# Eight-batch conditioned attention and gated feed-forward block with layer normalisation

A Trainium2 kernel in raw Bass, and a series of changes to it. Each change is traced through the code, then its result is given.

Each engine runs a prologue and then an unrolled loop `for n in range(LAST)` over 164 units: `NU` = 128 attention units, 16 per batch, with the feed-forward steps starting at unit 28 and batches overlapping. In a unit the tensor engine runs scores, maxima and at most one scheduled job, which goes through the shared bank `ps_j`. The scalar engine takes exponentials, tanh and high-part copies, the vector engine reduces maxima, scales results and gathers statistics, and gpsimd forms low parts and updates `xr`. The sync queue moves tensors between DRAM and SBUF. Beyond the order within a queue, everything is ordered by counting semaphores, where each awaited number stands for a fixed prefix of a producer's instructions.

## The inputs

The reference program's inputs, by name, type and shape:

~~~text
x: float32 [8, 512, 256]
cond_256: float32 [8, 64]
L0_cond_attn_gamma_w: float32 [256, 64]
L0_cond_attn_beta_w: float32 [256, 64]
L0_cond_W_q: float32 [256, 256]
L0_cond_W_k: float32 [256, 256]
L0_cond_W_v: float32 [256, 256]
L0_cond_W_o: float32 [256, 256]
L0_cond_attn_alpha_w: float32 [256, 64]
L0_cond_ffn_gamma_w: float32 [256, 64]
L0_cond_ffn_beta_w: float32 [256, 64]
L0_cond_gate_w: float32 [1024, 256]
L0_cond_hidden_w: float32 [1024, 256]
L0_cond_out_w: float32 [256, 1024]
L0_cond_out_b: float32 [256]
L0_cond_ffn_alpha_w: float32 [256, 64]
L1_cond_weight: float32 [256]
L1_cond_bias: float32 [256]
L1_cond_lin_w: float32 [256, 64]
L1_cond_lin_b: float32 [256]
~~~

## The kernel

This version passes the check below. Parts that the changes do not touch are left out, as marked.

~~~python
from contextlib import ExitStack
import concourse.bass as bass
from concourse import mybir
F32 = mybir.dt.float32
F32R = mybir.dt.float32r
ALU = mybir.AluOpType
ACT = mybir.ActivationFunctionType
AX = mybir.AxisListType
P = 128
B = 8
T = 512
D = 256
KC = D // P
TT = T // P
NH = 16
DH = D // NH
HG = 4
NG = NH // HG
DT = 64
HID = 4 * D
JC = HID // P
EPS_RMS = 1e-6
EPS_LN = 1e-5
SCALE = (NH / D) ** 0.5
UNITS = NG * TT
NU = B * UNITS
DS = T * NH // 2 // P
HT = T // 2
PIECES = 12
PIECE_AT = 2
GH_AT = 28
LAG = 2
NE = 2 * B * JC
LAST = GH_AT + LAG + NE + 6
SCHEDULE = (("MT", 1, 0), ("TR", 1, 1), ("FT", 1, -2), ("Q", 0, 1), ("K", 0, 1), ("MT", 2, 0), ("WO", 0, -1),
            ("WO", 1, -1), ("MT", 3, 0), ("FT", 0, -1), ("V", 0, 1), ("Q", 1, 1), ("K", 1, 1), ("MT", 0, 1),
            ("V", 1, 1), ("TR", 0, 2))
PRO = [("COEF", 0, 0), ("TR", 0, 0), ("TR", 1, 0), ("Q", 0, 0), ("K", 0, 0), ("Q", 1, 0), ("K", 1, 0), ("V", 0, 0),
       ("V", 1, 0), ("TAB", 0, 0), ("MT", 0, 0), ("TR", 0, 1)]
def job_at(n):
    kind, i, d = SCHEDULE[n % UNITS]
    b = n // UNITS + d
    return (kind, i, b) if n >= 0 and 0 <= b < B else None
JOBS = PRO + [job_at(n) for n in range(LAST) if job_at(n)]
JOB_NO = {job: no + 1 for no, job in enumerate(JOBS)}
def f_evac_at(hf):
    return GH_AT + LAG + JC * (hf + 1)
SC = sorted([(f_evac_at(hf), 0, ("F", hf)) for hf in range(2 * B)]
            + [(n + 1, 1, job_at(n)) for n in range(LAST) if job_at(n) and job_at(n)[0] == "WO"])
SC_NO = {what: no + 1 for no, (_, _, what) in enumerate(SC)}
def build(nc, dram):
    with ExitStack() as ctx:
        def sb(name, shape, dt=F32):
            return ctx.enter_context(nc.sbuf_tensor(name, shape, dt))
        def ps(name, shape):
            return ctx.enter_context(nc.psum_tensor(name, shape, F32))
        def sem(name):
            return ctx.enter_context(nc.semaphore(name))
        gh_hi = sb("gh_hi", [P, KC, 2, HID], F32R)
        gh_lo = sb("gh_lo", [P, KC, 2, HID], F32R)
        ow_hi = sb("ow_hi", [P, JC, D], F32R)
        ow_lo = sb("ow_lo", [P, JC, D], F32R)
        w_hi = sb("w_hi", [P, KC, 3, D], F32R)
        w_lo = sb("w_lo", [P, KC, 3, D], F32R)
        wo_hi = sb("wo_hi", [P, KC, D], F32R)
        wo_lo = sb("wo_lo", [P, KC, D], F32R)
        ident = sb("ident", [P, P])
        coef = sb("coef", [P, 4, KC, B])
        cond = sb("cond", [DT + 1, B])
# ... lines 70 to 122 left out
        stack_d = nc.dram_tensor("stack_scratch", (2, 2, HG, P * T), F32, kind="Internal").ap()
        o_d = nc.dram_tensor("out_scratch", (2, 2, P, T), F32, kind="Internal").ap()
        tab_d = nc.dram_tensor("table_scratch", (4, B, D), F32, kind="Internal").ap()
        r_d = nc.dram_tensor("reciprocal_scratch", (2, P * DS), F32, kind="Internal").ap()
        xa_in = sem("xa_in"); small_in = sem("small_in"); table_w_in = sem("table_w_in"); rows_in = sem("rows_in")
        wqk_in = sem("wqk_in"); wvo_in = sem("wvo_in"); w2_in = sem("w2_in"); w2_r = sem("w2_r")
        consts = sem("consts"); pad_written = sem("pad_written")
        w_hi_r = sem("w_hi_r"); w_lo_r = sem("w_lo_r"); coef_r = sem("coef_r")
        tab_c = sem("tab_c"); tab_p = sem("tab_p"); tab_w = sem("tab_w")
        tab_a_in = sem("tab_a_in"); tab_b_in = sem("tab_b_in")
        piece_in = [sem(f"piece_in{s}") for s in range(4)]; piece_hi = sem("piece_hi"); piece_lo = sem("piece_lo")
        eps_r = sem("eps_r")
        sq1 = sem("sq1"); rstd1_r = sem("rstd1_r"); xhat_r = sem("xhat_r")
        n_hi_r = sem("n_hi_r"); yn_r = sem("yn_r"); n_lo_r = sem("n_lo_r")
        qk_hi_r = sem("qk_hi_r"); qk_lo_r = sem("qk_lo_r"); v_st_r = sem("v_st_r"); v_c = sem("v_c")
        scr_w = [sem(f"scr_w{s}") for s in range(2)]; stack_in = [sem(f"stack_in{g}") for g in range(NG)]
        mx_full = sem("mx_full"); mx_red = sem("mx_red"); m_hi_r = sem("m_hi_r"); m_lo_r = sem("m_lo_r"); m_in = sem("m_in")
        s_full = sem("s_full"); p_r = sem("p_r"); av_done = sem("av_done")
        o_r = sem("o_r"); o_w = sem("o_w"); den_in = sem("den_in"); oc_in = sem("oc_in")
        rec_r = sem("rec_r"); rec_w = sem("rec_w"); rec_in = sem("rec_in")
        omul_r = sem("omul_r"); ohi_r = sem("ohi_r"); olo_r = sem("olo_r")
        job_full = sem("job_full"); sc_r = sem("sc_r"); x_add = sem("x_add")
        xr_in = [[sem(f"xr_in{h}{u}") for u in range(2)] for h in range(2)]
        sq2 = sem("sq2"); rstd2_r = sem("rstd2_r"); fx_r = sem("fx_r"); bias_r = sem("bias_r")
        n2_hi_r = sem("n2_hi_r"); yf_r = sem("yf_r"); n2_lo_r = sem("n2_lo_r")
        gh_full = sem("gh_full"); t_r = sem("t_r"); s_r = sem("s_r"); y_r = sem("y_r")
        a_hi_r = sem("a_hi_r"); a_lo_r = sem("a_lo_r"); f_done = sem("f_done")
        stat_r = sem("stat_r"); mv_r = sem("mv_r"); centre_r = sem("centre_r"); rstd3_r = sem("rstd3_r")
        z_r = sem("z_r"); out_w = [[sem(f"out_w{h}{u}") for u in range(2)] for h in range(2)]
        def max_pair(mp):
            return (ps_m, ps_s)[mp % 2] if mp < 2 * JC else ps_m
        def gh_bank(e):
            if e < NU - GH_AT:
                return ps_g[:]
            return (ps_g[:], ps_s[:, 0], ps_m[:, 0])[e % 3]
        def gh_bank_user(e):
            if e < NU - GH_AT:
                return e - 1
            before = [d for d in range(e) if (0 if d < NU - GH_AT else d % 3) == e % 3]
            return before[-1] if before else None
        block = ctx.enter_context(nc.Block())
        @block.sync
        def _(sp):
            sp.dma_start(xa[:], dram["x"][0]).then_inc(xa_in, 16)
            sp.dma_start(cond[0:DT, :], dram["cond"]).then_inc(small_in, 16)
            for i, name in enumerate(("gamma1", "beta1", "gamma2", "beta2")):
                sp.dma_start(ada_w[0:DT, i, :], dram[name]).then_inc(small_in, 16)
            for i, name in ((4, "out_b"), (5, "l1_w"), (6, "l1_b")):
                sp.dma_start(tab_rows[:, i, :], dram[name].partition_broadcast(B)).then_inc(rows_in, 16)
            sp.dma_start(w2[:], dram["l1_w"].partition_broadcast(P)).then_inc(w2_in, 16)
            sp.wait_ge(consts, 5)
            for c in range(2):
                for i, pad in enumerate((o_c, d_c)):
                    rows = stack_d[i, c].rearrange("j (r t n) -> (j r) t n", t=4, n=T)
                    sp.dma_start(rows[:, 3, :], pad[:]).then_inc(pad_written, 16)
            sp.wait_ge(xhat_r, TT)
            sp.dma_start(xa[:], dram["x"][1]).then_inc(xa_in, 16)
            sp.wait_ge(pad_written, 64)
            def stack_write(b, q):
                i, c, u = q % 2, q // 2, q % 2
                sp.wait_ge(qk_lo_r, 4 * b + q + 1)
                if b > 0:
                    for g in (2 * c, 2 * c + 1):
                        sp.wait_ge(stack_in[g], 32 * b)
                rows = stack_d[i, c].rearrange("j (r t n) -> (j r) t n", t=4, n=T)
                for t, src in enumerate(((qk_hi, qk_lo, qk_hi), (qk_hi, qk_hi, qk_lo))[i]):
                    sp.dma_start(rows[:, t, :], src[:, u, :].bitcast(F32)).then_inc(scr_w[u], 16)
            def stack_read(b, g):
# ... lines 191 to 193 left out
                if b > 0:
                    sp.wait_ge(s_full, 2 * (UNITS * (b - 1) + TT * (g + 1)))
                for i, dst in enumerate((qs, ks)):
                    src = stack_d[i, c, 2 * (g % 2):2 * (g % 2) + 2].rearrange("j (r n) -> r j n", n=T)
                    sp.dma_start(dst[:, g].bitcast(F32), src).then_inc(stack_in[g], 16)
# ... lines 199 to 212 left out
            def o_read(b, c):
# ... lines 214 to 219 left out
                rows = o_d[c].rearrange("g (i k d) n -> k (g i) d n", i=HG, k=2)
                sp.dma_start(o_c[:], rows[0]).then_inc(oc_in, 16)
            def rec_write(b, c):
                k = 2 * b + c
                sp.wait_ge(rec_r, k + 1)
                if b > 0:
                    sp.wait_ge(rec_in, 16 * (k - 1))
                sp.dma_start(r_d[c].rearrange("(p n) -> p n", n=DS), d_s[:]).then_inc(rec_w, 16)
# ... lines 228 to 244 left out
            def load_xa(b):
                sp.wait_ge(xhat_r, TT * b)
                sp.dma_start(xa[:], dram["x"][b]).then_inc(xa_in, 16)
# ... lines 248 to 253 left out
            def load_tab_a(b):
                if b > 0:
                    sp.wait_ge(bias_r, 2 * b)
                sp.dma_start(tab_a[:], tab_d[0:2, b, :].partition_broadcast(P)).then_inc(tab_a_in, 16)
            def load_tab_b(b):
                if b > 0:
                    sp.wait_ge(z_r, 8 * b)
                sp.dma_start(tab_b[:], tab_d[2:4, b, :].partition_broadcast(P)).then_inc(tab_b_in, 16)
            def store(b, h):
                sp.wait_ge(z_r, 4 * (2 * b + h + 1))
                sp.dma_start(dram["out"][b][:, 2 * h:2 * h + 2, :], xr[:, b % 2, 2 * h:2 * h + 2]).then_inc(out_w[h][b % 2], 16)
# ... lines 265 to 277 left out
            def unit(n):
                b, u = n // UNITS, n % UNITS
                def at(k, d):
                    return u == k and 0 <= b + d < B
                if PIECE_AT <= n < PIECE_AT + PIECES - 4:
                    load_piece(n - PIECE_AT + 4)
                if at(0, 0) and b > 0:
                    stack_read(b, 3)
                if at(0, -1):
                    o_write(b - 1, 3)
                if at(1, -1):
                    o_read(b - 1, 1)
                if at(1, 0):
                    max_rows(b, 1)
                if at(2, -3):
                    store(b - 3, 1)
                if at(2, -2):
                    load_tab_b(b - 2)
                if at(3, -1):
                    rec_write(b - 1, 1)
                    rec_read(b - 1, 1)
                    load_xr(b - 1, 1)
                if at(4, 1):
                    stack_write(b + 1, 0)
                if at(4, 0):
                    o_write(b, 0)
                if at(5, 1):
                    stack_write(b + 1, 1)
                if at(6, 0):
                    max_rows(b, 2)
                if at(6, 1):
                    stack_read(b + 1, 0)
                if at(8, 1):
                    stack_read(b + 1, 1)
                if at(8, 0):
                    o_write(b, 1)
                if at(9, 0):
                    o_read(b, 0)
                    max_rows(b, 3)
                if at(11, 0):
                    rec_write(b, 0)
                    rec_read(b, 0)
                if at(12, 1):
                    stack_write(b + 1, 2)
                if at(12, -2):
                    store(b - 2, 0)
                if at(12, 0):
                    o_write(b, 2)
                if at(13, 1):
                    stack_write(b + 1, 3)
                if at(13, 0):
                    load_xr(b, 0)
                if at(14, 1):
                    max_rows(b + 1, 0)
                    stack_read(b + 1, 2)
                if at(15, 3):
                    load_xa(b + 3)
                if at(15, 0):
                    load_tab_a(b)
            for n in range(LAST):
                unit(n)
            for h in range(2):
                for u in range(2):
                    sp.wait_ge(out_w[h][u], 16 * (B // 2))
        @block.gpsimd
        def _(pool):
            for i, name in ((4, "alpha1"), (5, "alpha2"), (6, "lin_w")):
                pool.dma_start(ada_w[0:DT, i, :], dram[name]).then_inc(table_w_in, 16)
            pool.dma_start(ada_w[DT:DT + 1, 6, :], dram["lin_b"].rearrange("(a n) -> a n", a=1)).then_inc(table_w_in, 16)
            for n, (ap, value) in enumerate(((ident[:], 0.0), (minus_half[:], -0.5), (cond[DT:DT + 1, :], 1.0), (o_c[:], 0.0),
                                             (d_c[:], 1.0))):
                pool.memset(ap, value).then_inc(consts, 1)
                pool.wait_ge(consts, n + 1)
            pool.affine_select(out=ident[:], in_=ident[:], compare_op=ALU.not_equal, fill=1.0, base=0,
                               pattern=[[-1, P]], channel_multiplier=1).then_inc(consts, 1)
            pool.wait_ge(consts, 6)
            roots = [0]
            def root(out, var, eps, made):
                roots[0] += 1
                pool.tensor_scalar(out, var, eps, None, ALU.add).then_inc(eps_r, 1)
                pool.wait_ge(eps_r, roots[0])
                pool.tensor_tensor(out, out, minus_half[:, 0:out.shape[1]], ALU.pow).then_inc(made, 1)
            def root1(b):
                pool.wait_ge(sq1, TT * (b + 1))
                if b > 1:
                    pool.wait_ge(xhat_r, TT * (b - 1))
                root(rstd1[:, b % 2], ss1[:, b % 2], EPS_RMS, rstd1_r)
            def n_low(b, k):
                pool.wait_ge(yn_r, 2 * b + k + 1)
                if b > 0:
                    pool.wait_ge(job_full, JOB_NO["V", 1, b - 1])
                pool.tensor_tensor(n_lo[:, k, :], y_n[:, k, :], n_hi[:, k, :].bitcast(F32), ALU.subtract)\
                    .then_inc(n_lo_r, 1)
            def v_copy(b, g):
                pool.wait_ge(v_st_r, 2 * (b + 1))
                if b > 0:
                    pool.wait_ge(av_done, UNITS * (b - 1) + TT * (g + 1))
                pool.tensor_copy(v[:, g, :, :, 0:DH], v_st[:, :, g * HG * DH:(g + 1) * HG * DH]
                                 .rearrange("p t (i d) -> p t i d", d=DH)).then_inc(v_c, 1)
            def piece_low(w):
                pool.wait_ge(piece_hi, w + 1)
                if w < 8:
                    h, k, i = w // 4, w // 2 % 2, w % 2
                    hi, lo = gh_hi[:, k, i, T * h:T * h + T], gh_lo[:, k, i, T * h:T * h + T]
                else:
                    rows = slice(2 * (w - 8), 2 * (w - 8) + 2)
                    hi, lo = (a[:, rows].rearrange("p j n -> p (j n)") for a in (ow_hi, ow_lo))
                pool.tensor_tensor(lo, piece[:, w % 4], hi.bitcast(F32), ALU.subtract).then_inc(piece_lo, 1)
            def a_low(e):
                pool.wait_ge(a_hi_r, e + 1)
                if e >= 4:
                    pool.wait_ge(f_done, e - 3)
                pool.tensor_tensor(a_lo[:, e % 4, :], act_y[:, e % 3, :], a_hi[:, e % 4, :].bitcast(F32), ALU.subtract)\
                    .then_inc(a_lo_r, 1)
            def o_norm(b, c):
                k = 2 * b + c
                pool.wait_ge(oc_in, 16 * (k + 1))
                pool.wait_ge(rec_in, 16 * (k + 1))
                pool.tensor_tensor(o_c[:], o_c[:], d_c[:], ALU.mult).then_inc(omul_r, 1)
            def o_low(b, c):
                pool.wait_ge(ohi_r, 2 * b + c + 1)
                pool.tensor_tensor(on_lo[:, c, :], o_c[:], on_hi[:, c, :].bitcast(F32), ALU.subtract).then_inc(olo_r, 1)
            def add_to_x(what):
                b, h = (what[1] // 2, what[1] % 2) if what[0] == "F" else (what[2], what[1])
                pool.wait_ge(sc_r, SC_NO[what])
                if what[0] == "WO":
                    pool.wait_ge(xr_in[h][b % 2], 16 * (b // 2 + 1))
                else:
                    pool.wait_ge(bias_r, 2 * b + h + 1)
                xs = xr[:, b % 2, 2 * h:2 * h + 2]
                pool.tensor_tensor(xs, xs, sc[:], ALU.add).then_inc(x_add, 1)
# ... lines 409 to 418 left out
            def add_bias(b, h):
                hf = 2 * b + h
                pool.wait_ge(fx_r, 2 * (hf + 1))
                pool.wait_ge(tab_a_in, 16 * (b + 1))
                xs = xr[:, b % 2, 2 * h:2 * h + 2]
                pool.tensor_tensor(xs, xs, tab_a[:, 1:2, :].broadcast_to([P, 2, D]), ALU.add).then_inc(bias_r, 1)
# ... lines 425 to 430 left out
            def moments(b, h):
                hf = 2 * b + h
                pool.wait_ge(mv_r, 2 * (hf + 1))
                pool.tensor_scalar(centre[:], mv[:, :, 0], -1.0, None, ALU.mult).then_inc(centre_r, 1)
                root(rstd3[:], mv[:, :, 1], EPS_LN, rstd3_r)
            def normalise(b, h):
                hf = 2 * b + h
                pool.wait_ge(centre_r, hf + 1)
                pool.wait_ge(rstd3_r, hf + 1)
                for t in range(2):
                    xs = xr[:, b % 2, 2 * h + t]
                    pool.tensor_scalar(xs, xs, centre[:, t:t + 1], rstd3[:, t:t + 1], ALU.add, ALU.mult).then_inc(z_r, 1)
            def weigh(b, h):
                hf = 2 * b + h
# ... lines 445 to 452 left out
            root1(0)
            pool.memset(v[:, :, :, :, DH:32], 1.0).then_inc(consts, 1)
            for k in range(KC):
                n_low(0, k)
# ... lines 457 to 467 left out
            def unit(n):
                b, u = n // UNITS, n % UNITS
                e = n - GH_AT - 1
                def at(k, d):
                    return u == k and 0 <= b + d < B
                if at(0, -3):
                    moments(b - 3, 1)
                    normalise(b - 3, 1)
                if at(1, -3):
                    weigh(b - 3, 1)
                if at(4, -1):
                    o_norm(b - 1, 1)
                if at(9, -1):
                    norm2(b - 1, 0)
                if at(10, -2):
                    moments(b - 2, 0)
                    normalise(b - 2, 0)
                if at(10, 2):
                    root1(b + 2)
                if at(12, -1):
                    norm2(b - 1, 1)
                if at(13, 0):
                    o_norm(b, 0)
                if 0 <= e < NE:
                    a_low(e)
                if PIECE_AT <= n < PIECE_AT + PIECES:
                    piece_low(n - PIECE_AT)
                if at(0, 1):
                    n_low(b + 1, 0)
                if at(1, 0) and b > 0:
                    v_copy(b, 3)
                if at(2, 1):
                    n_low(b + 1, 1)
                if at(3, -2):
                    n2_low(b - 2, 1)
                if at(5, -1):
                    o_low(b - 1, 1)
                if at(6, -2):
                    add_to_x(("F", 2 * (b - 2)))
                if at(7, -1):
                    add_to_x(("WO", 0, b - 1))
                if at(8, -1):
                    add_to_x(("WO", 1, b - 1))
                if at(9, -1):
                    add_bias(b - 1, 0)
                if at(10, -1):
                    n2_low(b - 1, 0)
                if at(11, -2):
                    weigh(b - 2, 0)
                if at(13, -1):
                    add_bias(b - 1, 1)
                if at(14, 0):
                    o_low(b, 0)
                if at(14, -2):
                    add_to_x(("F", 2 * (b - 2) + 1))
                if at(15, 1):
                    for g in range(NG - 1):
                        v_copy(b + 1, g)
            for n in range(LAST):
                unit(n)
        @block.scalar
        def _(act):
            for i, (name, arrived) in enumerate((("wq", wqk_in), ("wk", wqk_in), ("wv", wvo_in), ("wo", wvo_in))):
                act.dma_start(w_raw[:, :, i, :], dram[name].rearrange("(k p) n -> p k n", p=P)).then_inc(arrived, 16)
            squared = [0]
            def square(x, out, made):
                squared[0] += 1
                if squared[0] > 1:
                    act.wait_ge(sq1, sum_sq[0])
                    act.wait_ge(sq2, sum_sq[1])
                act.activation(junk[:], x, ACT.Square, scale=1.0 / DH, accum_out=out).then_inc(made, 1)
                sum_sq[0 if made is sq1 else 1] += 1
            sum_sq = [0, 0]
            def square1(b, t):
                if t == 0:
                    act.wait_ge(xa_in, 16 * (b + 1))
# ... lines 544 to 552 left out
            def norm1(b, t):
# ... lines 554 to 556 left out
                act.activation(nx[:, :, t, :], xa[:, t, :].rearrange("p (k n) -> p k n", k=KC), ACT.Copy,
                               scale=rstd1[:, b % 2, t:t + 1]).then_inc(xhat_r, 1)
            def y_copy(b, k, bank):
                act.wait_ge(job_full, JOB_NO["TR", k, b])
                act.activation(n_hi[:, k, :], bank, ACT.Identity, scale=coef[:, 0, k, b:b + 1], bias=coef[:, 1, k, b:b + 1])\
                    .then_inc(n_hi_r, 1)
# ... lines 563 to 570 left out
            def v_evac(b, w, bank):
                act.wait_ge(job_full, JOB_NO["V", w, b])
                if b > 0:
                    act.wait_ge(v_c, NG * b)
                act.activation(v_st[:, 2 * w:2 * w + 2].rearrange("p t n -> p (t n)"), bank, ACT.Copy).then_inc(v_st_r, 1)
            def max_high(b, g):
                n = NG * b + g
                act.wait_ge(job_full, JOB_NO["MT", g, b])
                if n > 0:
                    act.wait_ge(m_in, 64 * n)
                act.activation(m_hl[:, 0, :], ps_j[0:2 * HG * 2, 0:P], ACT.Copy, scale=-1.0).then_inc(m_hi_r, 1)
            def yf_copy(b, h):
                hf = 2 * b + h
                act.wait_ge(job_full, JOB_NO["FT", h, b])
                if hf > 1:
                    act.wait_ge(gh_full, JC * (hf - 1))
                for k in range(KC):
                    src = ps_j[:, k * HT:(k + 1) * HT]
                    act.activation(n2_hi[:, h, k, :], src, ACT.Identity, scale=coef[:, 2, k, b:b + 1],
                                   bias=coef[:, 3, k, b:b + 1]).then_inc(n2_hi_r, 1)
                    act.activation(y_f[:, k, :], src, ACT.Identity, scale=coef[:, 2, k, b:b + 1],
                                   bias=coef[:, 3, k, b:b + 1]).then_inc(yf_r, 1)
            def exps(n, h):
                act.wait_ge(s_full, 2 * n + h + 1)
                if n == 0 and h == 0:
                    act.wait_ge(w_lo_r, 3)
                if n == 1 and h == 0:
                    act.wait_ge(job_full, JOB_NO["TAB", 0, 0])
                if n > 1 and h == 0:
                    act.wait_ge(av_done, n - 1)
                act.activation(prob[:, n % 2, 2 * h:2 * h + 2, :], ps_s[:], ACT.Exp, scale=SCALE).then_inc(p_r, 1)
            def o_evac(b, g):
                n = NG * b + g
                act.wait_ge(av_done, TT * (n + 1))
                if n > 0:
                    act.wait_ge(o_w, 16 * n)
                act.activation(o_raw[:], ps_o[:], ACT.Copy).then_inc(o_r, 1)
            def o_high(b, c):
                act.wait_ge(omul_r, 2 * b + c + 1)
                if b > 0:
                    act.wait_ge(job_full, JOB_NO["WO", 1, b - 1])
                act.activation(on_hi[:, c, :], o_c[:], ACT.Copy).then_inc(ohi_r, 1)
            def tanh(e):
                act.wait_ge(gh_full, e + 1)
                if e >= 2:
                    act.wait_ge(y_r, e - 1)
                act.activation(gate_t[:, e % 2, :], gh_bank(e)[:, 0:HT], ACT.Tanh, scale=0.5).then_inc(t_r, 1)
            def a_high(e):
                act.wait_ge(y_r, e + 1)
                if e >= 4:
                    act.wait_ge(f_done, e - 3)
                act.activation(a_hi[:, e % 4, :], act_y[:, e % 3, :], ACT.Copy).then_inc(a_hi_r, 1)
            def piece_high(w):
                act.wait_ge(piece_in[w % 4], 16 * (w // 4 + 1))
# ... lines 625 to 629 left out
                act.activation(hi, piece[:, w % 4], ACT.Copy).then_inc(piece_hi, 1)
            def evac(job):
                kind, i, b = job
                if kind == "TR":
                    y_copy(b, i, ps_j[:])
                elif kind in "QK":
                    qk_high(b, 2 * i + "QK".index(kind), ps_j[:])
                elif kind == "V":
                    v_evac(b, i, ps_j[:])
                elif kind == "MT":
                    max_high(b, i)
                elif kind == "FT":
                    yf_copy(b, i)
            for t in range(TT):
                square1(0, t)
            for i, arrived in ((0, wqk_in), (2, wvo_in)):
                act.wait_ge(arrived, 32)
                for dst, src in ((w_hi[:, :, 0:2], w_raw[:, :, 0:2]),) if i == 0 else \
                        ((w_hi[:, :, 2], w_raw[:, :, 2]), (wo_hi[:], w_raw[:, :, 3])):
                    act.activation(dst, src, ACT.Copy).then_inc(w_hi_r, 1)
# ... lines 650 to 653 left out
            y_copy(0, 1, ps_g[:])
            for q, bank in enumerate((ps_s[:, 0], ps_s[:, 1], ps_m[:, 0], ps_m[:, 1])):
                qk_high(0, q, bank)
            v_evac(0, 0, ps_f[:].rearrange("p t n -> p (t n)"))
# ... lines 658 to 660 left out
            act.wait_ge(job_full, JOB_NO["TAB", 0, 0])
            act.wait_ge(rows_in, 48)
            act.activation(tab_rows[:, 0], ps_g[0:B, 0:D], ACT.Copy).then_inc(tab_c, 1)
            act.activation(tab_rows[:, 1], ps_g[0:B, D:2 * D], ACT.Copy).then_inc(tab_c, 1)
            act.activation(tab_rows[:, 2], ps_g[0:B, D:2 * D], ACT.Copy, scale=0.5).then_inc(tab_c, 1)
            act.activation(tab_rows[:, 3], ps_o[0:B, 0:D], ACT.Tanh).then_inc(tab_c, 1)
            for t in range(TT):
                norm1(1, t)
            max_high(0, 0)
            act.wait_ge(pad_written, 64)
            def unit(n):
                b, u = n // UNITS, n % UNITS
                e = n - GH_AT
                def at(k, d):
                    return u == k and 0 <= b + d < B
                if n < NU:
                    exps(n, 0)
                if u == 0 and 0 < n <= NU:
                    o_evac(b - 1, 3)
                elif u % TT == 0 and 0 < n < NU:
                    o_evac(b, u // TT - 1)
                if 0 <= e - 1 < NE:
                    a_high(e - 1)
                if n == 0:
                    evac(("TR", 0, 1))
                elif job_at(n - 1):
                    evac(job_at(n - 1))
                if at(5, -1):
                    o_high(b - 1, 1)
                if at(14, 0):
                    o_high(b, 0)
                if n < NU:
                    exps(n, 1)
                if 0 <= e < NE:
                    tanh(e)
                if PIECE_AT <= n < PIECE_AT + PIECES:
                    piece_high(n - PIECE_AT)
                if 4 <= u < 8 and 0 <= b + 2 < B:
                    square1(b + 2, u - 4)
                if 11 <= u < 15 and 0 <= b + 2 < B:
                    norm1(b + 2, u - 11)
                if at(8, -1):
                    square2(b - 1, 0, 0)
                    square2(b - 1, 0, 1)
                if at(9, -1):
                    square2(b - 1, 1, 0)
                if at(10, -1):
                    square2(b - 1, 1, 1)
            for n in range(LAST):
                unit(n)
        @block.vector
        def _(dve):
            def w_low(n, low, high, src):
                dve.wait_ge(w_hi_r, n)
                dve.tensor_tensor(low, src, high.bitcast(F32), ALU.subtract).then_inc(w_lo_r, 1)
            def qk_low(b, q, bank):
                u = q % 2
                dve.wait_ge(qk_hi_r, 4 * b + q + 1)
                dve.tensor_tensor(qk_lo[:, u, :], bank, qk_hi[:, u, :].bitcast(F32), ALU.subtract).then_inc(qk_lo_r, 1)
            def max_low(b, g):
                n = NG * b + g
                dve.wait_ge(m_hi_r, n + 1)
                dve.scalar_tensor_tensor(out=m_hl[:, 1, :], in0=ps_j[0:2 * HG * 2, 0:P], scalar=-1.0,
                                         in1=m_hl[:, 0, :].bitcast(F32), op0=ALU.mult, op1=ALU.subtract)\
                   .then_inc(m_lo_r, 1)
            def reduce_max(mp):
                n, h = mp // 2, mp % 2
                group, qt = n // TT, n % TT
                dve.wait_ge(mx_full, mp + 1)
                if qt == 0 and h == 0 and group >= 2:
                    dve.wait_ge(job_full, JOB_NO["MT", (group - 2) % NG, (group - 2) // NG])
                dve.tensor_reduce(mx[:, group % 2, :, h, qt], max_pair(mp)[:], AX.X, ALU.max).then_inc(mx_red, 1)
            def scale(what):
                no = SC_NO[what]
                if no > 1:
                    dve.wait_ge(x_add, no - 1)
                if what[0] == "F":
                    hf = what[1]
                    dve.wait_ge(f_done, JC * (hf + 1))
                    dve.wait_ge(tab_b_in, 16 * (hf // 2 + 1))
                    dve.tensor_tensor(sc[:], ps_f[:], tab_b[:, 0:1, :].broadcast_to([P, 2, D]), ALU.mult).then_inc(sc_r, 1)
                else:
                    dve.wait_ge(job_full, JOB_NO[what])
                    dve.wait_ge(tab_a_in, 16 * (what[2] + 1))
                    dve.tensor_tensor(sc[:], ps_j[:].rearrange("p (t n) -> p t n", t=2),
                                      tab_a[:, 0:1, :].broadcast_to([P, 2, D]), ALU.mult).then_inc(sc_r, 1)
            def o_recip(b, c):
                dve.wait_ge(den_in, 16 * (2 * b + c + 1))
                dve.reciprocal(d_s[:], d_s[:]).then_inc(rec_r, 1)
            def statistics(b, h):
                hf = 2 * b + h
                dve.wait_ge(x_add, SC_NO["F", hf])
                if hf > 0:
                    dve.wait_ge(rstd3_r, hf)
                for t in range(2):
                    dve.bn_stats(st[:, t, :], xr[:, b % 2, 2 * h + t]).then_inc(stat_r, 1)
                for t in range(2):
                    dve.wait_ge(stat_r, 2 * hf + t + 1)
                    dve.bn_aggr(mv[:, t, :], st[:, t, :]).then_inc(mv_r, 1)
            def gate(e):
                bank = gh_bank(e)
# ... lines 762 to 765 left out
                if e >= 3:
                    dve.wait_ge(a_lo_r, e - 2)
                dve.tensor_tensor(act_y[:, e % 3, :], bank[:, HT:T], gate_t[:, e % 2, :], ALU.mult).then_inc(y_r, 1)
            dve.wait_ge(rstd1_r, 1)
# ... lines 770 to 773 left out
            w_low(2, w_lo[:, :, 2], w_hi[:, :, 2], w_raw[:, :, 2])
            w_low(3, wo_lo[:], wo_hi[:], w_raw[:, :, 3])
            for q, bank in enumerate((ps_s[:, 0], ps_s[:, 1], ps_m[:, 0], ps_m[:, 1])):
                qk_low(0, q, bank)
            for mp in range(2 * JC):
                reduce_max(mp)
                if mp == 10:
                    max_low(0, 0)
            def unit(n):
                b, u = n // UNITS, n % UNITS
                e = n - GH_AT
                def at(k, d):
                    return u == k and 0 <= b + d < B
                if n + JC < NU:
                    reduce_max(2 * (n + JC))
                if at(6, -2):
                    scale(("F", 2 * (b - 2)))
                if at(14, -2):
                    scale(("F", 2 * (b - 2) + 1))
                job = job_at(n - 1)
                if job and job[0] in "QK":
                    qk_low(job[2], 2 * job[1] + "QK".index(job[0]), ps_j[:])
                elif job and job[0] == "MT":
                    max_low(job[2], job[1])
                elif job and job[0] == "WO":
                    scale(job)
                if at(2, -1):
                    o_recip(b - 1, 1)
                if at(11, 0):
                    o_recip(b, 0)
                if at(9, -2):
                    statistics(b - 2, 0)
                if at(15, -2):
                    statistics(b - 2, 1)
                if n + JC < NU:
                    reduce_max(2 * (n + JC) + 1)
                if 0 <= e < NE:
                    gate(e)
            for n in range(LAST):
                unit(n)
        @block.tensor
        def _(pe):
            W, WO, N, O = (w_hi, w_lo), (wo_hi, wo_lo), (n_hi, n_lo), (on_hi, on_lo)
            GH, N2, OW, A = (gh_hi, gh_lo), (n2_hi, n2_lo), (ow_hi, ow_lo), (a_hi, a_lo)
            PARTS = ((0, 0), (1, 0), (0, 1))
            def job_evacuated(job):
                kind, i, b = job
                if kind == "TR":
                    pe.wait_ge(yn_r, 2 * b + i + 1)
                elif kind in "QK":
                    pe.wait_ge(qk_lo_r, 4 * b + 2 * i + "QK".index(kind) + 1)
                elif kind == "V":
                    pe.wait_ge(v_st_r, 2 * b + i + 1)
                elif kind == "MT":
                    pe.wait_ge(m_lo_r, NG * b + i + 1)
                elif kind == "WO":
                    pe.wait_ge(sc_r, SC_NO[job])
                elif kind == "FT":
                    pe.wait_ge(yf_r, 2 * (2 * b + i + 1))
            def split_product(out, lhs, rhs):
                steps = [(a, c, k) for k in range(KC) for a, c in PARTS]
                for n, (a, c, k) in enumerate(steps):
                    mm = pe.matmul(out, lhs(a, k), rhs(c, k), start=(n == 0), stop=(n == len(steps) - 1))
                return mm
            def transposes(b, k, bank):
                pe.wait_ge(xhat_r, TT * (b + 1))
                for t in range(TT):
                    mm = pe.transpose(bank[:, t * P:(t + 1) * P], nx[:, k, t, :], ident[:])
                mm.then_inc(job_full, 1)
            def project_qk(b, q, bank):
                i, c = q % 2, q // 2
                pe.wait_ge(n_lo_r, 2 * (b + 1))
                split_product(bank, lambda a, k: W[a][:, k, i, c * P:(c + 1) * P], lambda a, k: N[a][:, k, :])\
                    .then_inc(job_full, 1)
            def project_v(b, w, bank):
                pe.wait_ge(n_lo_r, 2 * (b + 1))
                for t in (2 * w, 2 * w + 1):
                    mm = split_product(bank[:, D * (t % 2):D * (t % 2 + 1)],
                                       lambda a, k: N[a][:, k, t * P:(t + 1) * P], lambda a, k: W[a][:, k, 2, :])
                mm.then_inc(job_full, 1)
# ... lines 854 to 859 left out
            def max_transpose(b, g):
                pe.wait_ge(mx_red, 2 * TT * (NG * b + g + 1))
                pe.transpose(ps_j[0:2 * HG * 2, 0:P], mx[:, g % 2].rearrange("p s j t -> p (s j t)"), ident[:])\
                  .then_inc(job_full, 1)
# ... lines 864 to 885 left out
            def scores(n, j):
# ... lines 887 to 889 left out
                if n + j == 0:
                    pe.wait_ge(mx_red, 2 * JC)
                else:
                    pe.wait_ge(p_r, 2 * n + j)
# ... lines 894 to 909 left out
            def gate_hidden(e, steps):
                hf, j, bank = e // JC, e % JC, gh_bank(e)
                if steps[0] == 0:
# ... lines 913 to 915 left out
                    if e >= NU - GH_AT:
                        pe.wait_ge(p_r, 2 * NU)
                        pe.wait_ge(mx_red, 2 * NU)
                    if j == 0:
                        pe.wait_ge(n2_lo_r, 2 * (hf + 1))
# ... lines 921 to 928 left out
            def project_out(e):
                hf, j = e // JC, e % JC
                pe.wait_ge(a_lo_r, e + 1)
                if j == 0 and hf > 0:
                    pe.wait_ge(sc_r, SC_NO["F", hf - 1])
                for t in range(2):
                    for m, (a, c) in enumerate(PARTS):
                        mm = pe.matmul(ps_f[:, t, :], A[a][:, e % 4, t * P:(t + 1) * P], OW[c][:, j, :],
                                       start=(j == 0 and m == 0 and t == 0), stop=(j == JC - 1 and m == 2),
                                       skip_group_check=True)
                mm.then_inc(f_done, 1)
            def run(job):
                kind, i, b = job
                if kind == "TR":
                    transposes(b, i, ps_j)
                elif kind in "QK":
                    project_qk(b, 2 * i + "QK".index(kind), ps_j[:])
                elif kind == "V":
                    project_v(b, i, ps_j)
                elif kind == "MT":
                    max_transpose(b, i)
                elif kind == "WO":
                    project_o(b, i)
                elif kind == "FT":
                    ffn_transposes(b, i)
            pe.wait_ge(small_in, 16 * 5)
            for i in range(4):
                for k in range(KC):
                    n = KC * i + k
                    mm = pe.matmul(ps_o[:, n * B:(n + 1) * B], ada_w[0:DT, i, k * P:(k + 1) * P], cond[0:DT, :],
                                   start=(n == 0), stop=True, skip_group_check=True)
            mm.then_inc(job_full, 1)
            pe.wait_ge(consts, 6)
            transposes(0, 0, ps_j)
            transposes(0, 1, ps_g)
            pe.wait_ge(w_lo_r, 1)
            for q, bank in enumerate((ps_s[:, 0], ps_s[:, 1], ps_m[:, 0], ps_m[:, 1])):
                project_qk(0, q, bank)
            pe.wait_ge(w_lo_r, 2)
            project_v(0, 0, ps_f[:].rearrange("p t n -> p (t n)"))
            job_evacuated(("TR", 0, 0))
            project_v(0, 1, ps_j)
            pe.wait_ge(table_w_in, 64)
            job_evacuated(("TR", 1, 0))
            pe.wait_ge(coef_r, 1)
            for k in range(3):
                rows = DT + (k == 2)
                mm = pe.matmul(ps_g[0:B, D * k:D * (k + 1)] if k < 2 else ps_o[0:B, 0:D], cond[0:rows, :],
                               ada_w[0:rows, 4 + k, :], start=(k != 1), stop=True, skip_group_check=True)
            mm.then_inc(job_full, 1)
            for mp in range(2 * JC):
                max_scores(mp)
                if mp == 10:
                    job_evacuated(("V", 1, 0))
                    max_transpose(0, 0)
            job_evacuated(("MT", 0, 0))
            transposes(1, 0, ps_j)
            pe.wait_ge(tab_c, 4)
            pe.wait_ge(consts, 7)
            job_evacuated(("V", 0, 0))
            last = [("TR", 0, 1)]
            def unit(n):
                e = n - GH_AT
                for h in range(2):
                    if n < NU:
                        scores(n, h)
                    if n + JC < NU:
                        max_scores(2 * (n + JC) + h)
                    if h == 0 and 0 < n <= NU:
                        attend(n - 1)
                    if 0 <= e < NE:
                        gate_hidden(e, range(8) if h == 0 else range(8, 12))
                if 0 <= e - LAG < NE:
                    project_out(e - LAG)
                job = job_at(n)
                if job:
                    job_evacuated(last[0])
                    run(job)
                    last[0] = job
            for n in range(LAST):
                unit(n)
_TRANSPOSED = {
# ... lines 1011 to 1015 left out
_PLAIN = {"lin_b": "L1_cond_lin_b", "l1_w": "L1_cond_weight", "l1_b": "L1_cond_bias", "out_b": "L0_cond_out_b"}
def kernel(**inputs):
# ... lines 1018 to 1026 left out
    dram = {k[3:]: nc.dram_tensor(k, a.shape, mybir.dt.from_np(a.dtype), kind="ExternalInput").ap()
            for k, a in arrays.items()}
    dram["out"] = nc.dram_tensor("out_y", (B, P, TT, D), F32, kind="ExternalOutput").ap()
# ... lines 1030 to 1033 left out
~~~

## The check

Each version is built for the chip and then run in the instruction-level simulator with its race detector on. The run must end, and the outputs must be finite and agree with the reference within bounds. A version can fail by a data race (a PSUM bank conflict among them), a semaphore race, a deadlock, NaN or inf, wrong values, a read of memory that it has not written, or a refusal by the build. The simulator fills memory that was never written with NaN and refuses most reads of bytes that still belong to an earlier tile.

## Change 1, to the kernel above

~~~diff
--- before.py
+++ after.py
@@ -170,7 +170,7 @@
             for i, name in ((4, "out_b"), (5, "l1_w"), (6, "l1_b")):
                 sp.dma_start(tab_rows[:, i, :], dram[name].partition_broadcast(B)).then_inc(rows_in, 16)
             sp.dma_start(w2[:], dram["l1_w"].partition_broadcast(P)).then_inc(w2_in, 16)
-            sp.wait_ge(consts, 5)
+            sp.wait_ge(consts, 6)
             for c in range(2):
                 for i, pad in enumerate((o_c, d_c)):
                     rows = stack_d[i, c].rearrange("j (r t n) -> (j r) t n", t=4, n=T)
@@ -344,13 +344,14 @@
             for i, name in ((4, "alpha1"), (5, "alpha2"), (6, "lin_w")):
                 pool.dma_start(ada_w[0:DT, i, :], dram[name]).then_inc(table_w_in, 16)
             pool.dma_start(ada_w[DT:DT + 1, 6, :], dram["lin_b"].rearrange("(a n) -> a n", a=1)).then_inc(table_w_in, 16)
-            for n, (ap, value) in enumerate(((ident[:], 0.0), (minus_half[:], -0.5), (cond[DT:DT + 1, :], 1.0), (o_c[:], 0.0),
-                                             (d_c[:], 1.0))):
-                pool.memset(ap, value).then_inc(consts, 1)
-                pool.wait_ge(consts, n + 1)
+            pool.memset(ident[:], 0.0).then_inc(consts, 1)
+            pool.memset(minus_half[:], -0.5).then_inc(consts, 1)
+            pool.wait_ge(consts, 2)
             pool.affine_select(out=ident[:], in_=ident[:], compare_op=ALU.not_equal, fill=1.0, base=0,
                                pattern=[[-1, P]], channel_multiplier=1).then_inc(consts, 1)
-            pool.wait_ge(consts, 6)
+            pool.memset(cond[DT:DT + 1, :], 1.0).then_inc(consts, 1)
+            pool.memset(o_c[:], 0.0).then_inc(consts, 1)
+            pool.memset(d_c[:], 1.0).then_inc(consts, 1)
             roots = [0]
             def root(out, var, eps, made):
                 roots[0] += 1
@@ -958,7 +959,7 @@
                     mm = pe.matmul(ps_o[:, n * B:(n + 1) * B], ada_w[0:DT, i, k * P:(k + 1) * P], cond[0:DT, :],
                                    start=(n == 0), stop=True, skip_group_check=True)
             mm.then_inc(job_full, 1)
-            pe.wait_ge(consts, 6)
+            pe.wait_ge(consts, 3)
             transposes(0, 0, ps_j)
             transposes(0, 1, ps_g)
             pe.wait_ge(w_lo_r, 1)
@@ -969,6 +970,7 @@
             job_evacuated(("TR", 0, 0))
             project_v(0, 1, ps_j)
             pe.wait_ge(table_w_in, 64)
+            pe.wait_ge(consts, 4)
             job_evacuated(("TR", 1, 0))
             pe.wait_ge(coef_r, 1)
             for k in range(3):
~~~

The constant setup on the gpsimd queue is reordered, most of its waits are dropped, and the thresholds on `consts` in the sync and tensor queues are renumbered. Two things are to be checked: whether `consts` at 3 covers the `affine_select` on `ident` before `transposes` reads it, and whether row `DT` of `cond` and the pads `o_c` and `d_c` are written before their readers pass counts 4 and 6.

The gpsimd queue now fills `ident` and `minus_half`, waits for `consts` at 2, then issues `affine_select` and three memsets. Each Q7 core takes instructions in order and an instruction completes only when all eight cores have, so the third increment belongs to `affine_select`. The count 3 before `transposes(0, 0, ps_j)` covers `ident`.

The memsets of `cond[DT:DT+1, :]`, `o_c` and `d_c` are increments 4, 5 and 6, and the readers await 4 and 6, so those counts fit. The writes themselves are the problem. `ident` spans 128 partitions, so core 4 writes 64–79 in `affine_select`. The `cond` memset has one row, partition 64; as the first partition of its instruction it falls to core 0. The Trainium skill's "GPSIMD Engine Reference" says that a core starts the next instruction once its own share is done. Core 0 can thus write in 64–79 while core 4 still does, with no wait between. The tensors differ, but two cores writing the same 16 partitions at once is itself the hazard: a race on that slice.

`pool.memset(o_c[:], 0.0)` repeats the collision one instruction later, so the `cond` memset is met first.

Verdict: it fails with a data race.

Result: the version failed with a data race.

~~~text
RaceCondition: Serialization hazard (Pool instruction with Q7 core 4 writing SBUF partitions 64-79 then Pool instruction with Q7 core 0 writing SBUF partitions 64-79): the earlier instruction is Pool instruction #12 and engine Pool is only synchronized with Pool instructions through #10 when the current instruction issues; two Q7 cores both reading, or both writing, the same 16 SBUF partitions at the same time can corrupt data and hang the Pool engine (seen on trn2 hardware). Make the Pool engine wait for the earlier instruction's completion before it issues the current one.
Earlier instruction:
[cut]
~~~

## Change 2, to the kernel above

~~~diff
--- before.py
+++ after.py
@@ -525,6 +525,8 @@
                         v_copy(b + 1, g)
             for n in range(LAST):
                 unit(n)
+            pool.wait_ge(mv_r, 4 * B)
+            root(rstd3[:], mv[:, :, 1], EPS_LN, rstd3_r)
         @block.scalar
         def _(act):
             for i, (name, arrived) in enumerate((("wq", wqk_in), ("wk", wqk_in), ("wv", wvo_in), ("wo", wvo_in))):
@@ -673,8 +675,15 @@
                 e = n - GH_AT
                 def at(k, d):
                     return u == k and 0 <= b + d < B
+                job = ("TR", 0, 1) if n == 0 else job_at(n - 1)
+                if job and job[0] in ("Q", "K", "V", "MT"):
+                    evac(job)
                 if n < NU:
                     exps(n, 0)
+                if 0 <= e - 1 < NE:
+                    a_high(e - 1)
+                if n < NU:
+                    exps(n, 1)
                 if u == 0 and 0 < n <= NU:
                     o_evac(b - 1, 3)
                 elif u % TT == 0 and 0 < n < NU:
~~~

The gpsimd queue gains a closing `root` on `rstd3`, and the scalar `unit` gains early calls of `evac`, `a_high` and `exps(n, 1)`. Two things are to be checked: whether the closing `root` overwrites `rstd3` only after `normalise` has finished with it, and whether `p_r` and `a_hi_r` still stand for the same finished work at each count that `scores` and `a_low` await.

The closing `root` waits for `mv_r` at 32, which is two `bn_aggr` increments for each of 16 halves. `normalise(7, 1)` is issued at unit 160 of 164, ahead of it on the same queue. `weigh(7, 1)`, issued at unit 161, waits for `z_r` at 62, which covers both instructions of `normalise(7, 1)`, so `rstd3` is read before it is rewritten. No printed wait needs `rstd3_r` at 17.

In the scalar `unit` the old `exps(n, 1)` and `a_high(e - 1)` remain below the new ones. Unit 0 issues `exps(0, 0)`, `exps(0, 1)`, the evacuation of ("TR", 0, 1), then `exps(0, 1)` again. Both copies write `prob[:, 0, 2:4, :]` and wait only for `s_full` at 2, which stands behind `scores(0, 1)` and its wait for `p_r` at 1. The evacuation's `job_full` was raised before the tensor loop. No wait ahead of the second copy covers the first, and the Trainium skill's "ScalarE: Activation LUTs" has ACTIVATEs overlap: a race on `prob`.

`p_r` is also 3 after unit 0, releasing `scores(1, 1)` before `exps(1, 0)`. The doubled `a_high` first appears at unit 29, later.

Verdict: it fails with a data race.

Result: the version failed with a data race.

~~~text
RaceCondition: Single-core race (core 0)
WRITE(prob) without proper synchronization with prior op WRITE(prob) which is Activation instruction #37, but this WRITE is only synchronized with Activation instructions through #36.
Prior Instruction I-2331 : ACT Activation wait:S[s_full]>=2 out=[dt.float32@prob_set+1024:[[4096, 128], [1, 1024]]] in=[dt.float32@ps_s_set:[[1024, 128], [1, 1024]], 0, 0.25, 0] func=ActivationFunctionType.Exp  update:S[p_r]++1
Current Instruction I-2336 : ACT Activation wait:S[s_full]>=2 out=[dt.float32@prob_set+1024:[[4096, 128], [1, 1024]]] in=[dt.float32@ps_s_set:[[1024, 128], [1, 1024]], 0, 0.25, 0] func=ActivationFunctionType.Exp  update:S[p_r]++1
~~~

## Change 3, to the kernel above

~~~diff
--- before.py
+++ after.py
@@ -170,7 +170,7 @@
             for i, name in ((4, "out_b"), (5, "l1_w"), (6, "l1_b")):
                 sp.dma_start(tab_rows[:, i, :], dram[name].partition_broadcast(B)).then_inc(rows_in, 16)
             sp.dma_start(w2[:], dram["l1_w"].partition_broadcast(P)).then_inc(w2_in, 16)
-            sp.wait_ge(consts, 5)
+            sp.wait_ge(consts, 6)
             for c in range(2):
                 for i, pad in enumerate((o_c, d_c)):
                     rows = stack_d[i, c].rearrange("j (r t n) -> (j r) t n", t=4, n=T)
@@ -958,7 +958,7 @@
                     mm = pe.matmul(ps_o[:, n * B:(n + 1) * B], ada_w[0:DT, i, k * P:(k + 1) * P], cond[0:DT, :],
                                    start=(n == 0), stop=True, skip_group_check=True)
             mm.then_inc(job_full, 1)
-            pe.wait_ge(consts, 6)
+            pe.wait_ge(consts, 3)
             transposes(0, 0, ps_j)
             transposes(0, 1, ps_g)
             pe.wait_ge(w_lo_r, 1)
~~~

The sync queue's wait on `consts` before the pad writes rises from 5 to 6, and the tensor queue's wait before the first `transposes` falls from 6 to 3. Two things are to be checked: whether `affine_select` has finished `ident` before `transposes(0, 0, ps_j)` reads it, and whether `consts` reaches 6 without needing anything the sync queue issues after its wait.

Pool's first six increments of `consts` are `ident` (1), `minus_half` (2), row `DT` of `cond` (3), `o_c` (4), `d_c` (5) and `affine_select` (6). A count of 3 therefore does not cover `affine_select`. `transposes` has a wait of its own, though: `pe.wait_ge(xhat_r, TT * (b + 1))`, which is 4 for batch 0. An `xhat_r` increment marks a part of `nx` scaled by `rstd1`, as `scale=rstd1[:, b % 2, t:t + 1]` shows, and the vector queue opens with `dve.wait_ge(rstd1_r, 1)`. That first `rstd1_r` comes from `root1(0)`, which Pool issues after `pool.wait_ge(consts, 6)`. The chain from `consts` through `rstd1_r` and `xhat_r` puts the finished `ident` before both first transposes. The later matmul over `cond[0:rows, :]` with 65 rows reads the third memset, which 3 does cover.

Before its sixth increment Pool issues four DMAs without a wait, then memsets that wait only on `consts`. Nothing there needs the sync queue, so 6 arrives. `o_c` and `d_c`, increments 4 and 5, are finished when the pad writes read them.

Verdict: it passes the check.

Result: the version passed the check.

## Change 4, to the kernel above

~~~diff
--- before.py
+++ after.py
@@ -518,13 +518,15 @@
                     add_bias(b - 1, 1)
                 if at(14, 0):
                     o_low(b, 0)
-                if at(14, -2):
+                if at(14, -2) and n < LAST - JC:
                     add_to_x(("F", 2 * (b - 2) + 1))
                 if at(15, 1):
                     for g in range(NG - 1):
                         v_copy(b + 1, g)
             for n in range(LAST):
                 unit(n)
+            pool.wait_ge(mv_r, 4 * B)
+            root(rstd3[:], mv[:, :, 1], EPS_LN, rstd3_r)
         @block.scalar
         def _(act):
             for i, (name, arrived) in enumerate((("wq", wqk_in), ("wk", wqk_in), ("wv", wvo_in), ("wo", wvo_in))):
@@ -673,8 +675,15 @@
                 e = n - GH_AT
                 def at(k, d):
                     return u == k and 0 <= b + d < B
+                job = ("TR", 0, 1) if n == 0 else job_at(n - 1)
+                if job and job[0] in ("Q", "K", "V", "MT"):
+                    evac(job)
                 if n < NU:
                     exps(n, 0)
+                if 0 <= e - 1 < NE:
+                    a_high(e - 1)
+                if n < NU:
+                    exps(n, 1)
                 if u == 0 and 0 < n <= NU:
                     o_evac(b - 1, 3)
                 elif u % TT == 0 and 0 < n < NU:
~~~

One gpsimd `add_to_x` call is limited to `n < LAST - JC`, a closing `root` on `rstd3` is added, and the scalar `unit` gains early `evac`, `a_high` and `exps(n, 1)` calls. Two things are to be checked: whether `p_r` still counts each `exps` result as `scores` expects, and whether `x_add` reaches every count that `statistics` and `scale` await.

The old `exps(n, 1)` stays below the new one in the scalar `unit`. In unit 0 the early `evac` is skipped, because the job is a "TR", and `a_high` needs e of at least 1. The queue issues `exps(0, 0)`, `exps(0, 1)`, the "TR" evacuation, then `exps(0, 1)` again. Both copies write `prob[:, 0, 2:4, :]` and wait for `s_full` at 2. `scores(0, 1)` waited for `p_r` at 1, so that count proves only `exps(0, 0)`; the evacuation waits for a job the tensor queue issued in its prologue. Consecutive ACTIVATEs overlap and nothing ahead of the second copy awaits the first, so the second write to `prob` races with it. `p_r` also stands at 3, the number `scores(1, 1)` awaits for `exps(1, 0)`.

`LAST - JC` is 156, and `at(14, -2)` last holds at n = 158, so `add_to_x(("F", 15))` disappears. `SC_NO` has 32 entries with ("F", 15) last; `x_add` stops at 31. `scale` needs no more than 31, but `statistics(7, 1)` awaits 32 and `moments(7, 1)` then lacks `mv_r` at 32. That stall belongs to unit 159; unit 0 breaks first.

Verdict: it fails with a data race.

Result: the version failed with a data race.

~~~text
RaceCondition: Single-core race (core 0)
WRITE(prob) without proper synchronization with prior op WRITE(prob) which is Activation instruction #37, but this WRITE is only synchronized with Activation instructions through #36.
Prior Instruction I-2328 : ACT Activation wait:S[s_full]>=2 out=[dt.float32@prob_set+1024:[[4096, 128], [1, 1024]]] in=[dt.float32@ps_s_set:[[1024, 128], [1, 1024]], 0, 0.25, 0] func=ActivationFunctionType.Exp  update:S[p_r]++1
Current Instruction I-2333 : ACT Activation wait:S[s_full]>=2 out=[dt.float32@prob_set+1024:[[4096, 128], [1, 1024]]] in=[dt.float32@ps_s_set:[[1024, 128], [1, 1024]], 0, 0.25, 0] func=ActivationFunctionType.Exp  update:S[p_r]++1
~~~
